# Pass-1 semaphore numbering in a hand-synchronised macaron block: counts shifted by one, with start-up increments on each engine

A Trainium2 kernel in raw Bass, reviewed for correctness before it was run.

## The reference

~~~python
import numpy as np
import jax
import jax.numpy as jnp
def _softmax(x, axis=-1):
    return jax.nn.softmax(x, axis=axis)
def _gelu(x):
    return jax.nn.gelu(x, approximate=True)
def _silu(x):
    return jax.nn.silu(x)
def _sigmoid(x):
    return jax.nn.sigmoid(x)
def _layernorm(x, axis=-1, eps=1e-05):
    m = jnp.mean(x, axis=axis, keepdims=True)
    v = jnp.var(x, axis=axis, keepdims=True)
    return (x - m) / jnp.sqrt(v + eps)
def _scatter_add(tgt, idx, src, axis=0):
    return tgt.at[idx].add(src)
def _segment_sum(src, seg, n):
    return jax.ops.segment_sum(src, seg, n)
kernel_name = 'mk_macaron_d1_jaxref_r8_278a5f'
def setup_inputs(seed: int=0):
    np.random.seed(seed)
    _w = jnp.asarray
    def _L0_attn_setup():
        import jax, jax.numpy as jnp
        import numpy as np
        B, S, D = (4, 256, 128)
        key = jax.random.key(seed)
        k1, k2, k3, k4 = jax.random.split(key, 4)
        x = jax.random.normal(k1, (B, S, D), dtype=jnp.float32)
        Qw = jax.random.normal(k2, (D, D), dtype=jnp.float32) / 40
        Kw = jax.random.normal(k3, (D, D), dtype=jnp.float32) / 40
        Vw = jax.random.normal(k4, (D, D), dtype=jnp.float32) / 40
        return {'x': x, 'Qw': Qw, 'Kw': Kw, 'Vw': Vw}
    _L0_attn_in = _L0_attn_setup()
    def _L0_ffn_setup():
        import jax, jax.numpy as jnp
        import numpy as np
        B, T, D = (2, 256, 128)
        DCD = 512
        RET = 128
        NEXP = 512
        NKEYS = 64
        H = 4
        KPH = 8
        key = jax.random.key(seed)
        ks = jax.random.split(key, 10)
        s = lambda k, shape, scale: jax.random.normal(k, shape, jnp.float32) * scale
        return {'hidden_states': jax.random.normal(ks[0], (B, T, D), jnp.float32), 'Wg': s(ks[1], (D, DCD), 0.02), 'bg': jnp.zeros((DCD,), jnp.float32), 'Wu': s(ks[2], (D, DCD), 0.02), 'bu': jnp.zeros((DCD,), jnp.float32), 'Wd': s(ks[3], (DCD, D), 0.02), 'bd': jnp.zeros((D,), jnp.float32), 'Wq': s(ks[4], (D, RET * H), 0.02), 'keys': s(ks[5], (H, NKEYS, 2, RET // 2), 0.02), 'down_embed': s(ks[6], (NEXP, D), 0.02), 'up_embed': s(ks[7], (NEXP, D), 0.02)}
    _L0_ffn_in = _L0_ffn_setup()
    _d = {'L0_attn_x': _L0_attn_in['x'], 'L0_attn_Qw': _L0_attn_in['Qw'], 'L0_attn_Kw': _L0_attn_in['Kw'], 'L0_attn_Vw': _L0_attn_in['Vw'], 'L0_ffn_Wg': _L0_ffn_in['Wg'], 'L0_ffn_bg': _L0_ffn_in['bg'], 'L0_ffn_Wu': _L0_ffn_in['Wu'], 'L0_ffn_bu': _L0_ffn_in['bu'], 'L0_ffn_Wd': _L0_ffn_in['Wd'], 'L0_ffn_bd': _L0_ffn_in['bd'], 'L0_ffn_Wq': _L0_ffn_in['Wq'], 'L0_ffn_keys': _L0_ffn_in['keys'], 'L0_ffn_down_embed': _L0_ffn_in['down_embed'], 'L0_ffn_up_embed': _L0_ffn_in['up_embed']}
    _x0 = _d['L0_attn_x']
    _d['L0_attn_x'] = jax.random.normal(jax.random.fold_in(jax.random.key(seed), 1), (8, 256, 128), dtype=_x0.dtype)
    del _x0
    return _d
def reference(L0_attn_x, L0_attn_Qw, L0_attn_Kw, L0_attn_Vw, L0_ffn_Wg, L0_ffn_bg, L0_ffn_Wu, L0_ffn_bu, L0_ffn_Wd, L0_ffn_bd, L0_ffn_Wq, L0_ffn_keys, L0_ffn_down_embed, L0_ffn_up_embed):
    def _L0_attn_ref(x, Qw, Kw, Vw):
        import jax, jax.numpy as jnp
        import numpy as np
        B, S, D = (4, 256, 128)
        Q = x @ Qw
        K = x @ Kw
        V = x @ Vw
        d = x.shape[-1]
        S_len = x.shape[-2]
        mask = jnp.where(jnp.tril(jnp.ones((S_len, S_len), dtype=x.dtype)) == 0, -jnp.inf, 0.0).astype(x.dtype)
        scores = jnp.einsum('bqd,bkd->bqk', Q, K) / jnp.sqrt(jnp.asarray(d, x.dtype))
        scores = scores + mask
        attn = jax.nn.softmax(scores, axis=-1)
        return jnp.einsum('bqk,bkd->bqd', attn, V)
    def _L0_ffn_ref(hidden_states, Wg, bg, Wu, bu, Wd, bd, Wq, keys, down_embed, up_embed):
        import jax, jax.numpy as jnp
        import numpy as np
        B, T, D = (2, 256, 128)
        DCD = 512
        RET = 128
        NEXP = 512
        NKEYS = 64
        H = 4
        KPH = 8
        b, t, d = hidden_states.shape
        q = (hidden_states @ Wq).reshape(b, t, 2, H, RET // 2)
        sim = jnp.einsum('btphn,hkpn->pbthk', q, keys)
        sc, ix = jax.lax.top_k(sim, KPH)
        sx, sy = (sc[0], sc[1])
        ixx, ixy = (ix[0], ix[1])
        all_sc = (sx[..., :, None] + sy[..., None, :]).reshape(b, t, H, KPH * KPH)
        all_ix = (ixx[..., :, None] * NKEYS + ixy[..., None, :]).reshape(b, t, H, KPH * KPH)
        scores, pk = jax.lax.top_k(all_sc, KPH)
        idx = jnp.take_along_axis(all_ix, pk, axis=-1)
        de = down_embed[idx]
        ue = up_embed[idx]
        w = jnp.einsum('btd,bthkd->bthk', hidden_states, de)
        w = jax.nn.silu(w) * jax.nn.softmax(scores, axis=-1)
        experts_states = jnp.einsum('bthk,bthkd->btd', w, ue)
        mlp = jax.nn.silu(hidden_states @ Wg + bg) * (hidden_states @ Wu + bu) @ Wd + bd
        return mlp + experts_states
    x = L0_attn_x
    x = x + 0.5 * _L0_ffn_ref(_layernorm(x, axis=-1), L0_ffn_Wg, L0_ffn_bg, L0_ffn_Wu, L0_ffn_bu, L0_ffn_Wd, L0_ffn_bd, L0_ffn_Wq, L0_ffn_keys, L0_ffn_down_embed, L0_ffn_up_embed)
    x = x + _L0_attn_ref(_layernorm(x, axis=-1), L0_attn_Qw, L0_attn_Kw, L0_attn_Vw)
    x = x + 0.5 * _L0_ffn_ref(_layernorm(x, axis=-1), L0_ffn_Wg, L0_ffn_bg, L0_ffn_Wu, L0_ffn_bu, L0_ffn_Wd, L0_ffn_bd, L0_ffn_Wq, L0_ffn_keys, L0_ffn_down_embed, L0_ffn_up_embed)
    return x
_drawn_inputs = setup_inputs
def setup_inputs(seed=0):
    import zlib
    import numpy as np
    out = dict(_drawn_inputs(seed))
    spreads = {'L0_ffn_bg': (0.0, 0.8), 'L0_ffn_bu': (0.0, 0.8), 'L0_ffn_bd': (0.0, 0.1)}
    factors = {'L0_attn_Qw': 8.0,
     'L0_attn_Kw': 8.0,
     'L0_ffn_Wg': 4.388,
     'L0_ffn_Wu': 4.323,
     'L0_ffn_Wd': 3.937,
     'L0_ffn_Wq': 8.0,
     'L0_ffn_keys': 8.0,
     'L0_ffn_down_embed': 6.953,
     'L0_ffn_up_embed': 7.623}
    for name, (base, spread) in spreads.items():
        noise = np.random.default_rng([zlib.crc32(name.encode()), seed]).standard_normal(out[name].shape)
        drawn = base * np.exp(spread * noise) if base else spread * noise
        out[name] = jnp.asarray(drawn.astype(out[name].dtype))
    for name, factor in factors.items():
        out[name] = (out[name] * factor).astype(out[name].dtype)
    return out
~~~

## The kernel before

This version passed the check below.

~~~python
import numpy as np
import concourse.bass as bass
from concourse import mybir
from contextlib import ExitStack
B, S, D = 8, 256, 128
P = 128
NJ = S // P
F = 512
NE = 512
H, NK, NQ, TOP = 4, 64, 64, 8
NX = NE // NK
FC = F // P
G = NJ * H
NC = 24
EPS = 1e-5
SCALE = float(D) ** -0.5
NEG = -1e30
def build(nc, x_d, qw_d, kw_d, vw_d, wg_d, bg_d, wu_d, bu_d, wd_d, bd_d, wq_d, keys_d, down_d, up_d, out_d):
    f32 = mybir.dt.float32
    ALU = mybir.AluOpType
    ACT = mybir.ActivationFunctionType
    AX = mybir.AxisListType
    ctx = ExitStack()
    with ctx:
        def sb(name, shape):
            return ctx.enter_context(nc.sbuf_tensor(name, shape, f32))
        def sem(name):
            return ctx.enter_context(nc.semaphore(name))
        def sems(name, *dims):
            if not dims:
                return sem(name)
            return [sems(f"{name}_{k}", *dims[1:]) for k in range(dims[0])]
        wg = sb("wg", [P, F]); wu = sb("wu", [P, F]); wq = sb("wq", [P, 2 * H * NQ])
        wd = sb("wd", [P, FC, D]); up = sb("up", [P, FC, D]); down = sb("down", [P, FC, D])
        keys = sb("keys", [NK, H, 2 * NQ])
        qw = sb("qw", [P, D]); kw = sb("kw", [P, D]); vw = sb("vw", [P, D])
        brow = sb("brow", [2 * FC, P]); bias = sb("bias", [P, 2 * FC]); bd = sb("bd", [1, D])
        ident = sb("ident", [P, P])
        ones = sb("ones", [1, P])
        half = sb("half", [P, NJ])
        causal = sb("causal", [P, 3 * P])
        wqT = sb("wqT", [NQ, 2 * H, D])
        keyT = sb("keyT", [NQ, 2 * H, NK])
        qwT = sb("qwT", [P, D]); kwT = sb("kwT", [P, D])
        router = sb("router", [P, 2 * H * NK])
        qk = sb("qk", [P, D])
        downT = sb("downT", [P, NE])
        xin = sb("xin", [P, NJ, D])
        x1 = sb("x1", [P, NJ, D])
        x2 = sb("x2", [P, NJ, D])
        x3 = sb("x3", [P, NJ, D])
        LN1, LNA, LN2 = 0, 1, 2
        stats = sb("stats", [P, 3, NJ, 6])
        mv = sb("mv", [P, 3, NJ, 2])
        vare = sb("vare", [P, 3, NJ])
        rstd = sb("rstd", [P, 3, NJ])
        hn = sb("hn", [P, 3, NJ, D])
        hT = sb("hT", [P, 3, S])
        sims = sb("sims", [P, 2, NJ, 2, H * NK])
        best = sb("best", [P, 2, 2, G, TOP])
        cand = sb("cand", [P, 2, G, NC])
        top = sb("top", [P, 2, G, TOP])
        dtop = sb("dtop", [P, 2, G, TOP])
        etop = sb("etop", [P, 2, G, TOP])
        zsum = sb("zsum", [P, 2, G])
        lnz = sb("lnz", [P, 2, G])
        nbias = sb("nbias", [P, 2, G])
        gate = sb("gate", [P, 2, FC, S])
        upv = sb("upv", [P, 2, FC, S])
        act = sb("act", [P, 2, FC, S])
        sproj = sb("sproj", [P, 2, FC, S])
        pair = sb("pair", [P, NJ, H, NX * NK])
        prob = sb("prob", [P, NJ, H, NX * NK])
        dense = sb("dense", [P, NJ, NE])
        mass = sb("mass", [P, 2, NJ])
        wT = sb("wT", [P, NJ, FC, P])
        tv = sb("tv", [P, 2 * S])
        sc = sb("sc", [P, 3 * P])
        mx = sb("mx", [P, NJ]); nmx = sb("nmx", [P, NJ])
        pr = sb("pr", [P, 3 * P]); rs = sb("rs", [P, NJ]); rinv = sb("rinv", [P, NJ])
        prT = sb("prT", [P, 3 * P])
        bank = [ctx.enter_context(nc.psum_tensor(f"bank{i}", [P, 512], f32)) for i in range(8)]
        SIM, MLP, ST, Y, AUX = 0, 2, 5, 6, 7
        s_ld = {n: sem("ld_" + n) for n in ("wg", "wu", "wq", "wd", "up", "down", "keys", "qk", "vw", "b", "bd")}
        s_zero = sem("zeroed"); s_const = sem("constants")
        s_tr = sems("weights_transposed", 4)
        s_trc = sems("weights_transposed_copied", 4)
        s_fold = sems("weights_folded", 2)
        s_foldc = sems("weights_folded_copied", 2)
        s_x = sem("x_loaded"); s_out = sem("x3_stored")
        s_stat = sems("ln_stats", 3, NJ); s_mv = sems("ln_mean_var", 3); s_vare = sems("ln_var_eps", 3)
        s_rstd = sems("ln_rstd", 3); s_hn = sems("ln_normalised", 3); s_hTp = sems("ln_transposed", 3)
        s_hT = sems("ln_transposed_copied", 3)
        s_simp = sems("sims_multiplied", 2, NJ); s_sim = sems("sims_copied", 2, NJ)
        s_best = sems("side_best", 2); s_cand = sems("candidates", 2); s_top = sems("pair_best", 2)
        s_dtop = sems("top_shifted", 2); s_etop = sems("top_exp", 2); s_z = sems("softmax_sum", 2)
        s_lnz = sems("softmax_ln", 2); s_nb = sems("softmax_bias", 2)
        s_mlpp = sems("mlp_multiplied", 2, 6); s_mlp = sems("mlp_copied", 2, 6)
        s_act = sems("act_ready", 2)
        s_pair = sems("pair_sums", 2, NJ); s_exp = sems("pair_exp", 2, NJ); s_mask = sems("pair_masked", 2, NJ)
        s_add = sems("heads_added_once", 2, NJ); s_dense = sems("heads_added", 2, NJ); s_fix = sems("last_row", 2, NJ)
        s_sT = sems("dense_transposed", 2, NJ); s_wT = sems("weights_ready", 2, NJ)
        s_y = sems("ffn_multiplied", 2, NJ); s_res = sems("ffn_added", 2, NJ)
        s_tvp = sem("att_tv_multiplied"); s_tv = sem("att_tv_copied"); s_scp = sem("att_scores")
        s_sc = sem("att_masked"); s_mx = sem("att_max"); s_nmx = sem("att_bias"); s_pr = sem("att_probs")
        s_prTp = sem("att_probs_transposed"); s_prT = sem("att_probs_copied"); s_o = sem("att_out")
        s_rinv = sem("att_rinv"); s_x2 = sem("att_added")
        block = ctx.enter_context(nc.Block())
        def wait(eng, s, v):
            if not (isinstance(v, int) and v <= 0):
                eng.wait_ge(s, v)
        def steps(eng, step):
            step(2, 1, 0, -1, True, False)
            with eng.Fori(1, B) as it:
                n = []
                for k in (2, 1, -1):
                    reg = eng.alloc_register(f"step_plus_{k}" if k > 0 else "step_before")
                    eng.reg_add(reg, it, k)
                    n.append(eng.snap(reg, donate=True))
                step(n[0], n[1], it, n[2], True, True)
            step(B + 2, B + 1, B, B - 1, False, True)
        def passes(n1, n0, nm, first, second):
            out = []
            if first:
                out.append((0, n1, n0, 1, nm))
            if second:
                out.append((1, n0, nm, 0, n1) if first else (1, n0, nm, 1, nm))
            return out
        @block.sync
        def _(sp):
            for name, dst, src in (("wq", wq[:, :], wq_d), ("down", down[:, :, :], down_d.rearrange("(c p) d -> p c d", p=P)),
                                   ("wg", wg[:, :], wg_d), ("wu", wu[:, :], wu_d),
                                   ("up", up[:, :, :], up_d.rearrange("(c p) d -> p c d", p=P))):
                sp.dma_start(dst, src).then_inc(s_ld[name], 16)
            sp.dma_start(bd[:, :], bd_d.rearrange("(o d) -> o d", o=1)).then_inc(s_ld["bd"], 16)
            def store(b, count):
                for j in range(NJ):
                    sp.wait_ge(s_res[1][j], count)
                sp.dma_start(out_d[b].rearrange("(j p) d -> p j d", p=P), x3[:, :, :]).then_inc(s_out, 16)
            def load(b, count):
                for j in range(NJ):
                    sp.wait_ge(s_res[0][j], count)
                sp.dma_start(xin[:, :, :], x_d[b].rearrange("(j p) d -> p j d", p=P)).then_inc(s_x, 16)
            load(1, 1)
            with sp.Fori(1, B - 1) as it:
                load(it + 1, it + 1)
                store(it - 1, it)
            load(B - 1, B)
            store(B - 2, B - 1)
            store(B - 1, B)
            sp.wait_ge(s_out, 16 * B)
        @block.gpsimd
        def _(pool):
            nc.gpsimd.memset(ident[:, :], 0.0).then_inc(s_zero, 1)
            nc.gpsimd.memset(causal[:, :], 0.0).then_inc(s_zero, 1)
            pool.wait_ge(s_zero, 2)
            nc.gpsimd.affine_select(out=ident[:, :], in_=ident[:, :], compare_op=ALU.not_equal, fill=1.0, base=0,
                                    pattern=[[-1, P]], channel_multiplier=1).then_inc(s_const, 1)
            for b in (0, 2):
                blk = causal[:, b * P:(b + 1) * P]
                nc.gpsimd.affine_select(out=blk, in_=blk, compare_op=ALU.is_ge, fill=NEG, base=0,
                                        pattern=[[-1, P]], channel_multiplier=1).then_inc(s_const, 1)
            nc.gpsimd.memset(half[:, :], -0.5).then_inc(s_const, 1)
            nc.gpsimd.memset(ones[:, :], 1.0).then_inc(s_const, 1)
            pool.wait_ge(s_const, 5)
            def power(ln, count):
                pool.wait_ge(s_vare[ln], count)
                nc.gpsimd.tensor_tensor(rstd[:, ln, :], vare[:, ln, :], half[:, :], ALU.pow).then_inc(s_rstd[ln], 1)
            power(LN1, 1)
            def product(s, cur, prev):
                wait(pool, s_y[s][NJ - 1], prev)
                for k in (0, 1, 4, 5):
                    pool.wait_ge(s_mlp[s][k], cur)
                nc.gpsimd.tensor_tensor(act[:, s], gate[:, s], upv[:, s], ALU.mult).then_inc(s_act[s], 1)
            def sums(s, cur, prev, o, left, j):
                pool.wait_ge(s_sim[s][j], cur)
                wait(pool, s_mask[o][j], left)
                simx = sims[:, s, j, 0].rearrange("p (h k) -> p h k", h=H)[:, :, 0:NX]
                simy = sims[:, s, j, 1].rearrange("p (h k) -> p h k", h=H)
                nc.gpsimd.tensor_tensor(pair[:, j].rearrange("p h (x y) -> p h x y", x=NX),
                                        simx.unsqueeze(3).to_broadcast([P, H, NX, NK]),
                                        simy.unsqueeze(2).to_broadcast([P, H, NX, NK]), ALU.add).then_inc(s_pair[s][j], 1)
            def step(n2, n1, n0, nm, first, second):
                ps = passes(n1, n0, nm, first, second)
                for s, cur, prev, o, left in ps[:1]:
                    sums(s, cur, prev, o, left, 0)
                    product(s, cur, prev)
                    sums(s, cur, prev, o, left, 1)
                for s, cur, prev, o, left in ps[1:]:
                    product(s, cur, prev)
                if first:
                    power(LNA, n1)
                for s, cur, prev, o, left in ps[1:]:
                    sums(s, cur, prev, o, left, 0)
                if first:
                    power(LN1, n2)
                for s, cur, prev, o, left in ps[1:]:
                    sums(s, cur, prev, o, left, 1)
                if first:
                    power(LN2, n1)
            steps(pool, step)
        @block.scalar
        def _(act_):
            act_.dma_start(xin[:, :, :], x_d[0].rearrange("(j p) d -> p j d", p=P)).then_inc(s_x, 16)
            act_.dma_start(keys[:, :, :], keys_d.rearrange("h k s n -> k h (s n)")).then_inc(s_ld["keys"], 16)
            act_.dma_start(qw[:, :], qw_d).then_inc(s_ld["qk"], 16)
            act_.dma_start(kw[:, :], kw_d).then_inc(s_ld["qk"], 16)
            act_.dma_start(brow[0:FC, :], bg_d.rearrange("(c p) -> c p", p=P)).then_inc(s_ld["b"], 16)
            act_.dma_start(brow[FC:2 * FC, :], bu_d.rearrange("(c p) -> c p", p=P)).then_inc(s_ld["b"], 16)
            act_.dma_start(vw[:, :], vw_d).then_inc(s_ld["vw"], 16)
            act_.dma_start(wd[:, :, :], wd_d.rearrange("(c p) d -> p c d", p=P)).then_inc(s_ld["wd"], 16)
            def copy_hT(ln, count):
                act_.wait_ge(s_hTp[ln], count)
                nc.scalar.copy(hT[:, ln], bank[AUX][:, 0:S]).then_inc(s_hT[ln], 1)
            copy_hT(LN1, 1)
            act_.wait_ge(s_tr[0], 1)
            nc.scalar.copy(wqT[:, 0:H].rearrange("p g d -> p (g d)"), bank[0][0:NQ, :]).then_inc(s_trc[0], 1)
            act_.wait_ge(s_tr[1], 1)
            nc.scalar.copy(wqT[:, H:2 * H].rearrange("p g d -> p (g d)"), bank[1][0:NQ, :]).then_inc(s_trc[0], 1)
            nc.scalar.copy(keyT[:, :, :].rearrange("p g k -> p (g k)"), bank[2][0:NQ, :]).then_inc(s_trc[0], 1)
            act_.wait_ge(s_tr[2], 1)
            nc.scalar.copy(downT[:, :], bank[3][:, :]).then_inc(s_trc[1], 1)
            act_.wait_ge(s_fold[0], 1)
            nc.scalar.copy(router[:, :], bank[4][:, :]).then_inc(s_foldc[0], 1)
            act_.wait_ge(s_tr[3], 1)
            nc.scalar.copy(qwT[:, :], bank[5][:, 0:D]).then_inc(s_trc[2], 1)
            nc.scalar.copy(kwT[:, :], bank[5][:, D:2 * D]).then_inc(s_trc[2], 1)
            nc.scalar.copy(bias[:, :], bank[5][:, 2 * D:2 * D + 2 * FC]).then_inc(s_trc[3], 1)
            act_.wait_ge(s_trc[3], 1)
            act_.wait_ge(s_fold[1], 1)
            nc.scalar.copy(qk[:, :], bank[6][:, 0:D]).then_inc(s_foldc[1], 1)
            def hidden(s, cur, prev):
                for j in range(NJ):
                    act_.wait_ge(s_simp[s][j], cur)
                    wait(act_, s_pair[s][j], prev)
                    wait(act_, s_best[s], prev)
                    nc.scalar.copy(sims[:, s, j].rearrange("p a k -> p (a k)"), bank[SIM + j][:, :]).then_inc(s_sim[s][j], 1)
                wait(act_, s_act[s], prev)
                for k in range(6):
                    act_.wait_ge(s_mlpp[s][k], cur)
                    b = bank[MLP + k % 3]
                    if k in (2, 3):
                        for j in range(NJ):
                            wait(act_, s_wT[s][j], prev)
                        c = 2 * (k - 2)
                        ins = nc.scalar.activation(sproj[:, s, c:c + 2].rearrange("p c t -> p (c t)"), b[:, :], ACT.Silu)
                    else:
                        dst, func, b0, c0 = (gate, ACT.Silu, 0, 2 * k) if k < 2 else (upv, ACT.Identity, FC, 2 * (k - 4))
                        for i in range(2):
                            ins = nc.scalar.activation(dst[:, s, c0 + i], b[:, i * S:(i + 1) * S], func,
                                                       bias=bias[:, b0 + c0 + i:b0 + c0 + i + 1])
                    ins.then_inc(s_mlp[s][k], 1)
            def normaliser(s, cur):
                act_.wait_ge(s_dtop[s], cur)
                nc.scalar.activation(etop[:, s], dtop[:, s], ACT.Exp).then_inc(s_etop[s], 1)
                act_.wait_ge(s_z[s], cur)
                nc.scalar.activation(lnz[:, s], zsum[:, s], ACT.Ln).then_inc(s_lnz[s], 1)
            def exps(s, cur, prev, o, left, j):
                act_.wait_ge(s_nb[s], cur)
                act_.wait_ge(s_pair[s][j], cur)
                wait(act_, s_dense[o][j], left)
                for h in range(H):
                    ins = nc.scalar.activation(prob[:, j, h], pair[:, j, h], ACT.Exp,
                                               bias=nbias[:, s, j * H + h:j * H + h + 1])
                ins.then_inc(s_exp[s][j], 1)
            def step(n2, n1, n0, nm, first, second):
                ps = passes(n1, n0, nm, first, second)
                for s, cur, prev, o, left in ps:
                    if s == 1:
                        copy_hT(LN2, cur)
                    hidden(s, cur, prev)
                for s, cur, prev, o, left in ps:
                    normaliser(s, cur)
                for j in range(NJ):
                    exps(*ps[0], j)
                for p_ in ps[1:]:
                    exps(*p_, 0)
                if first:
                    copy_hT(LNA, n1)
                    act_.wait_ge(s_tvp, n1)
                    nc.scalar.copy(tv[:, :], bank[AUX][:, :]).then_inc(s_tv, 1)
                if first:
                    act_.wait_ge(s_nmx, n1)
                    act_.wait_ge(s_sc, n1)
                    nc.scalar.activation(pr[:, 0:P], sc[:, 0:P], ACT.Exp, bias=nmx[:, 0:1], scale=SCALE,
                                         accum_out=rs[:, 0:1])
                    nc.scalar.activation(pr[:, P:3 * P], sc[:, P:3 * P], ACT.Exp, bias=nmx[:, 1:2], scale=SCALE,
                                         accum_out=rs[:, 1:2]).then_inc(s_pr, 1)
                for p_ in ps[1:]:
                    exps(*p_, 1)
                if first:
                    copy_hT(LN1, n2)
                    act_.wait_ge(s_prTp, n1)
                    nc.scalar.copy(prT[:, :], bank[AUX][:, 0:3 * P]).then_inc(s_prT, 1)
            steps(act_, step)
        @block.vector
        def _(dve):
            src_of = {LN1: xin, LNA: x1, LN2: x2}
            def statistics(ln, count, j):
                nc.vector.bn_stats(stats[:, ln, j], src_of[ln][:, j]).then_inc(s_stat[ln][j], 1)
            def variance(ln, count, before):
                for j in range(NJ):
                    static_wait()
                    dve.wait_ge(s_stat[ln][j], count)
                    ins = nc.vector.bn_aggr(mv[:, ln, j], stats[:, ln, j])
                ins.then_inc(s_mv[ln], 1)
                dve.wait_ge(s_mv[ln], count)
                wait(dve, s_rstd[ln], before)
                nc.vector.tensor_scalar_add(vare[:, ln, :], mv[:, ln, :, 1], EPS).then_inc(s_vare[ln], 1)
            def normalise(ln, count, before):
                dve.wait_ge(s_rstd[ln], count)
                wait(dve, s_hTp[ln], before)
                for j in range(NJ):
                    ins = nc.vector.tensor_scalar(hn[:, ln, j], src_of[ln][:, j], mv[:, ln, j, 0:1],
                                                  rstd[:, ln, j:j + 1], ALU.subtract, ALU.mult)
                ins.then_inc(s_hn[ln], 1)
            def static_wait():
                dve.wait_ge(s_const, 5)
            dve.wait_ge(s_x, 16)
            for j in range(NJ):
                statistics(LN1, 1, j)
            variance(LN1, 1, 0)
            normalise(LN1, 1, 0)
            def search(s, cur):
                for j in range(NJ):
                    static_wait()
                    dve.wait_ge(s_sim[s][j], cur)
                    for side in range(2):
                        for h in range(H):
                            ins = nc.vector.max(best[:, s, side, j * H + h], sims[:, s, j, side, h * NK:(h + 1) * NK])
                ins.then_inc(s_best[s], 1)
                dve.wait_ge(s_best[s], cur)
                bx, by = best[:, s, 0], best[:, s, 1]
                nc.vector.tensor_tensor(cand[:, s, :, 0:8], bx[:, :, 0:1].to_broadcast([P, G, 8]), by, ALU.add)
                nc.vector.tensor_tensor(cand[:, s, :, 8:20].rearrange("p g (a b) -> p g a b", a=3),
                                        bx[:, :, 1:4].unsqueeze(3).to_broadcast([P, G, 3, 4]),
                                        by[:, :, 0:4].unsqueeze(2).to_broadcast([P, G, 3, 4]), ALU.add)
                nc.vector.tensor_tensor(cand[:, s, :, 20:24], bx[:, :, 4:8], by[:, :, 0:1].to_broadcast([P, G, 4]),
                                        ALU.add).then_inc(s_cand[s], 1)
                static_wait()
                dve.wait_ge(s_cand[s], cur)
                for g in range(G):
                    ins = nc.vector.max(top[:, s, g], cand[:, s, g])
                ins.then_inc(s_top[s], 1)
                dve.wait_ge(s_top[s], cur)
                nc.vector.tensor_tensor(dtop[:, s], top[:, s], top[:, s, :, 0:1].to_broadcast([P, G, TOP]),
                                        ALU.subtract).then_inc(s_dtop[s], 1)
            def softmax_sum(s, cur):
                dve.wait_ge(s_etop[s], cur)
                nc.vector.tensor_reduce(zsum[:, s], etop[:, s], AX.X, ALU.add).then_inc(s_z[s], 1)
            def softmax_bias(s, cur):
                dve.wait_ge(s_lnz[s], cur)
                nc.vector.scalar_tensor_tensor(out=nbias[:, s], in0=top[:, s, :, 0], scalar=-1.0, in1=lnz[:, s],
                                               op0=ALU.mult, op1=ALU.subtract).then_inc(s_nb[s], 1)
            def choose(s, cur, prev, o, left, j):
                dve.wait_ge(s_exp[s][j], cur)
                for h in range(H):
                    ins = nc.vector.scalar_tensor_tensor(out=prob[:, j, h], in0=pair[:, j, h],
                                                         scalar=top[:, s, j * H + h, TOP - 1:TOP], in1=prob[:, j, h],
                                                         op0=ALU.is_ge, op1=ALU.mult)
                ins.then_inc(s_mask[s][j], 1)
                dve.wait_ge(s_mask[s][j], cur)
                nc.vector.tensor_tensor(prob[:, j, 0:2], prob[:, j, 0:2], prob[:, j, 2:4], ALU.add).then_inc(s_add[s][j], 1)
                dve.wait_ge(s_add[s][j], cur)
                wait(dve, s_sT[o][j], left)
                nc.vector.scalar_tensor_tensor(out=dense[:, j], in0=prob[:, j, 0], scalar=1.0, in1=prob[:, j, 1],
                                               op0=ALU.mult, op1=ALU.add,
                                               accum_out=mass[:, s, j:j + 1]).then_inc(s_dense[s][j], 1)
                dve.wait_ge(s_dense[s][j], cur)
                nc.vector.tensor_scalar(dense[:, j, NE - 1:NE], dense[:, j, NE - 1:NE], mass[:, s, j:j + 1], float(H),
                                        ALU.subtract, ALU.add).then_inc(s_fix[s][j], 1)
            def weigh(s, cur, prev, o, left, j):
                dve.wait_ge(s_sT[s][j], cur)
                dve.wait_ge(s_mlp[s][3], cur)
                wait(dve, s_y[o][j], left)
                nc.vector.tensor_tensor(wT[:, j], bank[ST][:, :].rearrange("p (c t) -> p c t", c=FC),
                                        sproj[:, s, :, j * P:(j + 1) * P], ALU.mult).then_inc(s_wT[s][j], 1)
            def residual(s, cur, j):
                dve.wait_ge(s_y[s][j], cur)
                src, dst = (xin, x1) if s == 0 else (x2, x3)
                nc.vector.scalar_tensor_tensor(out=dst[:, j], in0=bank[Y][:, 0:D], scalar=0.5, in1=src[:, j],
                                               op0=ALU.mult, op1=ALU.add).then_inc(s_res[s][j], 1)
            def step(n2, n1, n0, nm, first, second):
                ps = passes(n1, n0, nm, first, second)
                if second:
                    normalise(LN2, n0, nm)
                for s, cur, prev, o, left in ps:
                    search(s, cur)
                for s, cur, prev, o, left in ps:
                    softmax_sum(s, cur)
                for s, cur, prev, o, left in ps:
                    softmax_bias(s, cur)
                p0 = ps[0]
                s, cur = p0[0], p0[1]
                if s == 1:
                    for j in range(NJ):
                        if j == 0:
                            dve.wait_ge(s_out, 16 * (B - 1))
                        choose(*p0, j)
                        weigh(*p0, j)
                        residual(s, cur, j)
                    return
                choose(*p0, 0)
                weigh(*p0, 0)
                wait(dve, s_x2, n0)
                choose(*p0, 1)
                residual(s, cur, 0)
                weigh(*p0, 1)
                dve.wait_ge(s_res[0][0], n1)
                statistics(LNA, n1, 0)
                residual(s, cur, 1)
                dve.wait_ge(s_res[0][1], n1)
                statistics(LNA, n1, 1)
                variance(LNA, n1, n0)
                if second:
                    choose(*ps[1], 0)
                normalise(LNA, n1, n0)
                if second:
                    weigh(*ps[1], 0)
                dve.wait_ge(s_scp, n1)
                nc.vector.tensor_tensor(sc[:, :], bank[AUX][:, 0:3 * P], causal[:, :], ALU.add).then_inc(s_sc, 1)
                dve.wait_ge(s_sc, n1)
                nc.vector.reduce_max(mx[:, 0:1], sc[:, 0:P], AX.X)
                nc.vector.reduce_max(mx[:, 1:2], sc[:, P:3 * P], AX.X).then_inc(s_mx, 1)
                dve.wait_ge(s_mx, n1)
                nc.vector.tensor_scalar(nmx[:, :], mx[:, :], -SCALE, None, ALU.mult).then_inc(s_nmx, 1)
                if second:
                    dve.wait_ge(s_out, nm * 16)
                    residual(1, n0, 0)
                dve.wait_ge(s_x, n2 * 16)
                for j in range(NJ):
                    statistics(LN1, n2, j)
                variance(LN1, n2, n1)
                if second:
                    choose(*ps[1], 1)
                normalise(LN1, n2, n1)
                dve.wait_ge(s_pr, n1)
                nc.vector.reciprocal(rinv[:, :], rs[:, :]).then_inc(s_rinv, 1)
                if second:
                    weigh(*ps[1], 1)
                    residual(1, n0, 1)
                    dve.wait_ge(s_res[1][1], n0)
                dve.wait_ge(s_rinv, n1)
                dve.wait_ge(s_o, n1)
                for j in range(NJ):
                    ins = nc.vector.scalar_tensor_tensor(out=x2[:, j], in0=bank[AUX][:, j * P:(j + 1) * P],
                                                         scalar=rinv[:, j:j + 1], in1=x1[:, j],
                                                         op0=ALU.mult, op1=ALU.add)
                ins.then_inc(s_x2, 1)
                dve.wait_ge(s_x2, n1)
                for j in range(NJ):
                    statistics(LN2, n1, j)
                variance(LN2, n1, n0)
            steps(dve, step)
        @block.tensor
        def _(pe):
            mm, tr = nc.tensor.matmul, nc.tensor.transpose
            def transpose_h(ln, count):
                pe.wait_ge(s_hn[ln], count)
                for j in range(NJ):
                    ins = tr(bank[AUX][:, j * P:(j + 1) * P], hn[:, ln, j], ident[:, :])
                ins.then_inc(s_hTp[ln], 1)
            pe.wait_ge(s_const, 5)
            transpose_h(LN1, 1)
            pe.wait_ge(s_ld["wq"], 16)
            for g in range(2 * H):
                ins = tr(bank[g // H][0:NQ, (g % H) * D:(g % H + 1) * D], wq[:, g * NQ:(g + 1) * NQ], ident[:, :])
                if g % H == H - 1 and g < H:
                    ins.then_inc(s_tr[0], 1)
            pe.wait_ge(s_ld["keys"], 16)
            for side in range(2):
                for h in range(H):
                    g = side * H + h
                    ins = tr(bank[2][0:NQ, g * NK:(g + 1) * NK], keys[:, h, side * NQ:(side + 1) * NQ],
                             ident[0:NK, 0:NK])
            ins.then_inc(s_tr[1], 1)
            pe.wait_ge(s_ld["down"], 16)
            for c in range(FC):
                ins = tr(bank[3][:, c * P:(c + 1) * P], down[:, c], ident[:, :])
            ins.then_inc(s_tr[2], 1)
            pe.wait_ge(s_trc[0], 3)
            for g in range(2 * H):
                ins = mm(bank[4][:, g * NK:(g + 1) * NK], wqT[:, g], keyT[:, g], start=True, stop=True)
            ins.then_inc(s_fold[0], 1)
            pe.wait_ge(s_ld["qk"], 32)
            tr(bank[5][:, 0:D], qw[:, :], ident[:, :])
            tr(bank[5][:, D:2 * D], kw[:, :], ident[:, :])
            pe.wait_ge(s_ld["b"], 32)
            tr(bank[5][:, 2 * D:2 * D + 2 * FC], brow[:, :], ident[0:2 * FC, 0:2 * FC]).then_inc(s_tr[3], 1)
            pe.wait_ge(s_trc[2], 2)
            mm(bank[6][:, 0:D], qwT[:, :], kwT[:, :], start=True, stop=True).then_inc(s_fold[1], 1)
            pe.wait_ge(s_foldc[0], 1)
            pe.wait_ge(s_trc[1], 1)
            pe.wait_ge(s_foldc[1], 1)
            for name in ("wg", "wu", "vw", "wd", "up", "bd"):
                pe.wait_ge(s_ld[name], 16)
            def hidden(s, cur, prev, o, left):
                ln = LN1 if s == 0 else LN2
                pe.wait_ge(s_hT[ln], cur)
                for j in range(NJ):
                    wait(pe, s_sim[o][j], left)
                    mm(bank[SIM + j][:, :], hT[:, ln, j * P:(j + 1) * P], router[:, :], start=True,
                       stop=True).then_inc(s_simp[s][j], 1)
                for k in range(6):
                    if k < 3:
                        wait(pe, s_mlp[o][k + 3], left)
                    else:
                        pe.wait_ge(s_mlp[s][k - 3], cur)
                    w = (wg, downT, wu)[k // 2]
                    for i in range(2):
                        c = 2 * (k % 2) + i
                        ins = mm(bank[MLP + k % 3][:, i * S:(i + 1) * S], w[:, c * P:(c + 1) * P], hT[:, ln], start=True,
                                 stop=True)
                    ins.then_inc(s_mlpp[s][k], 1)
            def turn(s, cur, prev, o, left, j):
                pe.wait_ge(s_fix[s][j], cur)
                if j == 0:
                    wait(pe, s_wT[o][NJ - 1], left)
                else:
                    pe.wait_ge(s_wT[s][j - 1], cur)
                for c in range(FC):
                    ins = tr(bank[ST][:, c * P:(c + 1) * P], dense[:, j, c * P:(c + 1) * P], ident[:, :])
                ins.then_inc(s_sT[s][j], 1)
            def output(s, cur, prev, o, left, j):
                if j == 0:
                    wait(pe, s_res[o][NJ - 1], left)
                else:
                    pe.wait_ge(s_res[s][j - 1], cur)
                pe.wait_ge(s_act[s], cur)
                y = bank[Y][:, 0:D]
                mm(y, ones[:, :], bd[:, :], start=True, stop=False)
                for c in range(FC):
                    mm(y, act[:, s, c, j * P:(j + 1) * P], wd[:, c], start=False, stop=False)
                pe.wait_ge(s_wT[s][j], cur)
                for c in range(FC):
                    ins = mm(y, wT[:, j, c], up[:, c], start=False, stop=c == FC - 1)
                ins.then_inc(s_y[s][j], 1)
            def step(n2, n1, n0, nm, first, second):
                ps = passes(n1, n0, nm, first, second)
                for p_ in ps:
                    if p_[0] == 1:
                        transpose_h(LN2, n0)
                    hidden(*p_)
                p0 = ps[0]
                for j in range(NJ):
                    turn(*p0, j)
                    output(*p0, j)
                if not first:
                    return
                transpose_h(LNA, n1)
                pe.wait_ge(s_hT[LNA], n1)
                mm(bank[AUX][:, 0:S], qk[:, :], hT[:, LNA], start=True, stop=True)
                for j in range(NJ):
                    ins = mm(bank[AUX][:, S + j * P:S + (j + 1) * P], hT[:, LNA, j * P:(j + 1) * P], vw[:, :],
                             start=True, stop=True)
                ins.then_inc(s_tvp, 1)
                pe.wait_ge(s_tv, n1)
                mm(bank[AUX][:, 0:P], tv[:, 0:P], hT[:, LNA, 0:P], start=True, stop=True)
                mm(bank[AUX][:, P:3 * P], tv[:, P:2 * P], hT[:, LNA], start=True, stop=True).then_inc(s_scp, 1)
                if second:
                    turn(*ps[1], 0)
                    output(*ps[1], 0)
                pe.wait_ge(s_sc, n1)
                transpose_h(LN1, n2)
                if second:
                    turn(*ps[1], 1)
                    output(*ps[1], 1)
                pe.wait_ge(s_hT[LN1], n2)
                pe.wait_ge(s_pr, n1)
                for b in range(3):
                    ins = tr(bank[AUX][:, b * P:(b + 1) * P], pr[:, b * P:(b + 1) * P], ident[:, :])
                ins.then_inc(s_prTp, 1)
                pe.wait_ge(s_prT, n1)
                o = bank[AUX]
                mm(o[:, 0:D], prT[:, 0:P], tv[:, S:S + D], start=True, stop=True)
                mm(o[:, D:2 * D], prT[:, P:2 * P], tv[:, S:S + D], start=True, stop=False)
                mm(o[:, D:2 * D], prT[:, 2 * P:3 * P], tv[:, S + D:S + 2 * D], start=False, stop=True).then_inc(s_o, 1)
            steps(pe, step)
_INS = ["L0_attn_x", "L0_attn_Qw", "L0_attn_Kw", "L0_attn_Vw", "L0_ffn_Wg", "L0_ffn_bg", "L0_ffn_Wu", "L0_ffn_bu",
        "L0_ffn_Wd", "L0_ffn_bd", "L0_ffn_Wq", "L0_ffn_keys", "L0_ffn_down_embed", "L0_ffn_up_embed"]
def kernel(**inputs):
    import concourse.bacc as bacc
    from concourse.bass_utils import run_bass_kernel_spmd
    nc = bacc.Bacc("TRN2", target_bir_lowering=False, num_devices=1)
    arrays, args = {}, []
    for name in _INS:
        a = np.ascontiguousarray(inputs[name])
        arrays["in_" + name] = a
        args.append(nc.dram_tensor("in_" + name, a.shape, mybir.dt.from_np(a.dtype), kind="ExternalInput").ap())
    args.append(nc.dram_tensor("out_x", (B, S, D), mybir.dt.float32, kind="ExternalOutput").ap())
    build(nc, *args)
    r = run_bass_kernel_spmd(nc, [arrays], core_ids=[0])
    return r.results[0]["out_x"]
~~~

## The change

The pipelined loop runs pass 0 of one batch beside pass 1 of the batch before it, so pass-1 semaphores used to lag and the loop kept an extra register holding the step minus one. Each engine now credits the pass-1 semaphores it owns with one increment before the first step, as though a pass 1 had already run there. Both passes can then use the same counts `n1` and `n0`, and the `nm` register and its arithmetic go away. The store semaphore gets the same treatment with a credit of 16.

~~~diff
--- before.py
+++ after.py
@@ -109,24 +109,28 @@
         def wait(eng, s, v):
             if not (isinstance(v, int) and v <= 0):
                 eng.wait_ge(s, v)
         def steps(eng, step):
-            step(2, 1, 0, -1, True, False)
+            step(2, 1, 0, True, False)
             with eng.Fori(1, B) as it:
                 n = []
-                for k in (2, 1, -1):
-                    reg = eng.alloc_register(f"step_plus_{k}" if k > 0 else "step_before")
+                for k in (2, 1):
+                    reg = eng.alloc_register(f"step_plus_{k}")
                     eng.reg_add(reg, it, k)
                     n.append(eng.snap(reg, donate=True))
-                step(n[0], n[1], it, n[2], True, True)
-            step(B + 2, B + 1, B, B - 1, False, True)
-        def passes(n1, n0, nm, first, second):
+                step(n[0], n[1], it, True, True)
+            step(B + 2, B + 1, B, False, True)
+        def passes(n1, n0, first, second):
             out = []
             if first:
-                out.append((0, n1, n0, 1, nm))
+                out.append((0, n1, n0, 1, n0))
             if second:
-                out.append((1, n0, nm, 0, n1) if first else (1, n0, nm, 1, nm))
+                out.append((1, n1, n0, 0, n1) if first else (1, n1, n0, 1, n0))
             return out
+        def skip_pass_1(eng, *lists):
+            for s in lists:
+                for x in s if isinstance(s, list) else [s]:
+                    eng.sem_inc(x, 1)
         @block.sync
         def _(sp):
             for name, dst, src in (("wq", wq[:, :], wq_d), ("down", down[:, :, :], down_d.rearrange("(c p) d -> p c d", p=P)),
                                    ("wg", wg[:, :], wg_d), ("wu", wu[:, :], wu_d),
@@ -140,16 +144,17 @@
             def load(b, count):
                 for j in range(NJ):
                     sp.wait_ge(s_res[0][j], count)
                 sp.dma_start(xin[:, :, :], x_d[b].rearrange("(j p) d -> p j d", p=P)).then_inc(s_x, 16)
+            sp.sem_inc(s_out, 16)
             load(1, 1)
             with sp.Fori(1, B - 1) as it:
                 load(it + 1, it + 1)
-                store(it - 1, it)
+                store(it - 1, it + 1)
             load(B - 1, B)
-            store(B - 2, B - 1)
-            store(B - 1, B)
-            sp.wait_ge(s_out, 16 * B)
+            store(B - 2, B)
+            store(B - 1, B + 1)
+            sp.wait_ge(s_out, 16 * (B + 1))
         @block.gpsimd
         def _(pool):
             nc.gpsimd.memset(ident[:, :], 0.0).then_inc(s_zero, 1)
             nc.gpsimd.memset(causal[:, :], 0.0).then_inc(s_zero, 1)
@@ -166,8 +171,9 @@
             def power(ln, count):
                 pool.wait_ge(s_vare[ln], count)
                 nc.gpsimd.tensor_tensor(rstd[:, ln, :], vare[:, ln, :], half[:, :], ALU.pow).then_inc(s_rstd[ln], 1)
             power(LN1, 1)
+            skip_pass_1(pool, s_pair[1], s_act[1])
             def product(s, cur, prev):
                 wait(pool, s_y[s][NJ - 1], prev)
                 for k in (0, 1, 4, 5):
                     pool.wait_ge(s_mlp[s][k], cur)
@@ -179,10 +185,10 @@
                 simy = sims[:, s, j, 1].rearrange("p (h k) -> p h k", h=H)
                 nc.gpsimd.tensor_tensor(pair[:, j].rearrange("p h (x y) -> p h x y", x=NX),
                                         simx.unsqueeze(3).to_broadcast([P, H, NX, NK]),
                                         simy.unsqueeze(2).to_broadcast([P, H, NX, NK]), ALU.add).then_inc(s_pair[s][j], 1)
-            def step(n2, n1, n0, nm, first, second):
-                ps = passes(n1, n0, nm, first, second)
+            def step(n2, n1, n0, first, second):
+                ps = passes(n1, n0, first, second)
                 for s, cur, prev, o, left in ps[:1]:
                     sums(s, cur, prev, o, left, 0)
                     product(s, cur, prev)
                     sums(s, cur, prev, o, left, 1)
@@ -262,10 +268,10 @@
                 for h in range(H):
                     ins = nc.scalar.activation(prob[:, j, h], pair[:, j, h], ACT.Exp,
                                                bias=nbias[:, s, j * H + h:j * H + h + 1])
                 ins.then_inc(s_exp[s][j], 1)
-            def step(n2, n1, n0, nm, first, second):
-                ps = passes(n1, n0, nm, first, second)
+            def step(n2, n1, n0, first, second):
+                ps = passes(n1, n0, first, second)
                 for s, cur, prev, o, left in ps:
                     if s == 1:
                         copy_hT(LN2, cur)
                     hidden(s, cur, prev)
@@ -291,8 +297,9 @@
                 if first:
                     copy_hT(LN1, n2)
                     act_.wait_ge(s_prTp, n1)
                     nc.scalar.copy(prT[:, :], bank[AUX][:, 0:3 * P]).then_inc(s_prT, 1)
+            skip_pass_1(act_, s_hT[LN2], s_sim[1], s_mlp[1], s_etop[1], s_lnz[1], s_exp[1])
             steps(act_, step)
         @block.vector
         def _(dve):
             src_of = {LN1: xin, LNA: x1, LN2: x2}
@@ -379,12 +386,12 @@
                 dve.wait_ge(s_y[s][j], cur)
                 src, dst = (xin, x1) if s == 0 else (x2, x3)
                 nc.vector.scalar_tensor_tensor(out=dst[:, j], in0=bank[Y][:, 0:D], scalar=0.5, in1=src[:, j],
                                                op0=ALU.mult, op1=ALU.add).then_inc(s_res[s][j], 1)
-            def step(n2, n1, n0, nm, first, second):
-                ps = passes(n1, n0, nm, first, second)
-                if second:
-                    normalise(LN2, n0, nm)
+            def step(n2, n1, n0, first, second):
+                ps = passes(n1, n0, first, second)
+                if second:
+                    normalise(LN2, n0, n0)
                 for s, cur, prev, o, left in ps:
                     search(s, cur)
                 for s, cur, prev, o, left in ps:
                     softmax_sum(s, cur)
@@ -394,9 +401,9 @@
                 s, cur = p0[0], p0[1]
                 if s == 1:
                     for j in range(NJ):
                         if j == 0:
-                            dve.wait_ge(s_out, 16 * (B - 1))
+                            dve.wait_ge(s_out, 16 * n0)
                         choose(*p0, j)
                         weigh(*p0, j)
                         residual(s, cur, j)
                     return
@@ -424,10 +431,10 @@
                 nc.vector.reduce_max(mx[:, 1:2], sc[:, P:3 * P], AX.X).then_inc(s_mx, 1)
                 dve.wait_ge(s_mx, n1)
                 nc.vector.tensor_scalar(nmx[:, :], mx[:, :], -SCALE, None, ALU.mult).then_inc(s_nmx, 1)
                 if second:
-                    dve.wait_ge(s_out, nm * 16)
-                    residual(1, n0, 0)
+                    dve.wait_ge(s_out, n0 * 16)
+                    residual(1, n1, 0)
                 dve.wait_ge(s_x, n2 * 16)
                 for j in range(NJ):
                     statistics(LN1, n2, j)
                 variance(LN1, n2, n1)
@@ -437,10 +444,10 @@
                 dve.wait_ge(s_pr, n1)
                 nc.vector.reciprocal(rinv[:, :], rs[:, :]).then_inc(s_rinv, 1)
                 if second:
                     weigh(*ps[1], 1)
-                    residual(1, n0, 1)
-                    dve.wait_ge(s_res[1][1], n0)
+                    residual(1, n1, 1)
+                    dve.wait_ge(s_res[1][1], n1)
                 dve.wait_ge(s_rinv, n1)
                 dve.wait_ge(s_o, n1)
                 for j in range(NJ):
                     ins = nc.vector.scalar_tensor_tensor(out=x2[:, j], in0=bank[AUX][:, j * P:(j + 1) * P],
@@ -450,8 +457,10 @@
                 dve.wait_ge(s_x2, n1)
                 for j in range(NJ):
                     statistics(LN2, n1, j)
                 variance(LN2, n1, n0)
+            skip_pass_1(dve, s_hn[LN2], s_best[1], s_cand[1], s_top[1], s_dtop[1], s_z[1], s_nb[1], s_mask[1], s_add[1],
+                        s_dense[1], s_fix[1], s_wT[1], s_res[1])
             steps(dve, step)
         @block.tensor
         def _(pe):
             mm, tr = nc.tensor.matmul, nc.tensor.transpose
@@ -534,13 +543,13 @@
                 pe.wait_ge(s_wT[s][j], cur)
                 for c in range(FC):
                     ins = mm(y, wT[:, j, c], up[:, c], start=False, stop=c == FC - 1)
                 ins.then_inc(s_y[s][j], 1)
-            def step(n2, n1, n0, nm, first, second):
-                ps = passes(n1, n0, nm, first, second)
+            def step(n2, n1, n0, first, second):
+                ps = passes(n1, n0, first, second)
                 for p_ in ps:
                     if p_[0] == 1:
-                        transpose_h(LN2, n0)
+                        transpose_h(LN2, n1)
                     hidden(*p_)
                 p0 = ps[0]
                 for j in range(NJ):
                     turn(*p0, j)
@@ -574,8 +583,9 @@
                 o = bank[AUX]
                 mm(o[:, 0:D], prT[:, 0:P], tv[:, S:S + D], start=True, stop=True)
                 mm(o[:, D:2 * D], prT[:, P:2 * P], tv[:, S:S + D], start=True, stop=False)
                 mm(o[:, D:2 * D], prT[:, 2 * P:3 * P], tv[:, S + D:S + 2 * D], start=False, stop=True).then_inc(s_o, 1)
+            skip_pass_1(pe, s_hTp[LN2], s_simp[1], s_mlpp[1], s_sT[1], s_y[1])
             steps(pe, step)
 _INS = ["L0_attn_x", "L0_attn_Qw", "L0_attn_Kw", "L0_attn_Vw", "L0_ffn_Wg", "L0_ffn_bg", "L0_ffn_Wu", "L0_ffn_bu",
         "L0_ffn_Wd", "L0_ffn_bd", "L0_ffn_Wq", "L0_ffn_keys", "L0_ffn_down_embed", "L0_ffn_up_embed"]
 def kernel(**inputs):
~~~

## The check

The check is the build for the chip, then a run in the instruction-level simulator with its race detector on. The run must end, and the outputs must be finite and agree with the reference within bounds. The ways it can end:

A. it passes
B. a data race: two accesses to the same memory (SBUF, PSUM or DRAM) that nothing orders, a PSUM bank conflict among them
C. a semaphore race: a wait that different increments can meet, or an increment or clear that is not ordered with a wait and can change what the wait sees
D. deadlock or hang: instructions wait on each other for ever, whether the build finds the cycle, the simulator stops, or the run times out
E. NaN or inf turns up in an output or on the way
F. wrong values: finite, but they differ from the reference by more than the check allows
G. a read of memory that was never written or still holds another tile's data, or an access out of bounds
H. the build refuses the kernel: no space, an operand or instruction that the hardware rules do not allow, or a check of the builder such as low-precision accumulation
I. the chip stops the program with an error

## The review, before the run

The change should be a pure renumbering. Every wait on a pass-1 semaphore must rise by exactly one, and each such semaphore must receive exactly one credit, from the engine that later increments it. Data movement, shapes, banks and numerics are untouched, so the audit is about counts.

**Credits against semaphores.** These indexed families carry a pass index.
- Pool increments `s_pair` and `s_act`, and credits both.
- ScalarE increments `s_sim`, `s_mlp`, `s_etop`, `s_lnz`, `s_exp`, and credits all five plus `s_hT[LN2]`.
- VectorE increments `s_best`, `s_cand`, `s_top`, `s_dtop`, `s_z`, `s_nb`, `s_mask`, `s_add`, `s_dense`, `s_fix`, `s_wT`, `s_res`, and credits all twelve plus `s_hn[LN2]`.
- TensorE increments `s_simp`, `s_mlpp`, `s_sT`, `s_y`, and credits all four plus `s_hTp[LN2]`.

That is all 23 families. `skip_pass_1` walks lists, so all six `s_mlp[1]` entries, all six `s_mlpp[1]` entries and both `j` entries elsewhere are credited.

**LN2 semaphores left unshifted.** `s_stat`, `s_mv`, `s_vare` and `s_rstd` for LN2 get no credit. Their waits keep the old numbers: `variance(LN2, n1, n0)`, `power(LN2, n1)`, and the first argument of `normalise(LN2, n0, n0)`. The second argument of that call waits on `s_hTp[LN2]`, which is credited, and moved from `nm` to `n0`. `transpose_h(LN2, n1)` and `copy_hT(LN2, cur)` moved up by one. This mixed call is the easiest place to slip, and it is consistent.

**Step 0.** `passes(1, 0, True, False)` gives `(0, 1, 0, 1, 0)`. The zero waits are dropped by `wait`, as -1 was before.

**Trip 1.** Pass 0 has `left` = 1 on pass-1 semaphores, met by the credits. Pass 1 is `(1, 2, 1, 0, 1)`: `prev` 1 is the credit and `cur` 2 is the credit plus the first real increment.

**Last step.** This is `(1, 9, 8, 1, 8)`. `s_hn[LN2]` reaches 1 + 7 + 1 = 9. `s_hTp[LN2]` stands at 1 + 7 = 8 when `normalise` needs 8. `s_rstd[LN2]` reaches 8 without a credit.

**Stores.** `s_out` starts at 16. In trip t VectorE waits for 16t, meaning the credit plus t-1 stores, so batch t-2 has left `x3` before it is overwritten. The last step waits for 128 = 16 + 7·16. `store(it - 1, it + 1)`, `store(B - 2, B)` and `store(B - 1, B + 1)` match the credited `s_res[1]`. The final wait is 144 = 16 + 8·16. Loads wait on `s_res[0]`, which has no credit and is unchanged.

**Ambiguous waits.** A credit could cause trouble if a wait for 1 could race the next increment and nothing ordered that increment after the credit.
- `s_best[1]` guards the `sims` copies, and `search` raises it only after both copies have signalled `s_sim[1]`.
- `s_wT[1]` guards `sproj`, and `weigh` first waits on `s_mlp[1][3]`.
- `s_y[1]` guards `act`, and `output` needs `s_act[1]`.
- TensorE's `s_wT[1][1]` and `s_res[1][1]` waits precede its own transposes and matmuls that lead to those increments.
- A store cannot supply VectorE's first 16, since it needs `s_res[1]` at 2, which follows that wait.

Each credit precedes the real increments in the same engine's program, so their order is fixed. No engine waits for a pass-1 credit before giving its own, so start-up cannot deadlock.

**Leftovers.** No use of `nm` survives. `n0 * 16` now multiplies the loop value `it`, where a snapped register was multiplied before. SyncE already does arithmetic on such a value.

**Least trusted place.** `sp.sem_inc(s_out, 16)` puts a non-DMA increment on a DMA semaphore. The Trainium skill's "DMA: Bandwidth & Descriptors" advises a dedicated semaphore that is zero at first DMA use. The credit is a whole 16, issued by SyncE before any store, and only one store is in flight at a time. The counts therefore stay unambiguous, and what remains is whether a builder check objects.

A 0.87, B 0.02, C 0.04, D 0.03, E 0.005, F 0.01, G 0.005, H 0.015, I 0.005

Forecast: A

## The result

The version passed the check.

## Which parts matter

Each of these was run through the same check:

- the change without its part at lines 147 to 170 (from `store(it - 1, it)`) of the kernel before: deadlocked ("DeadlockException: Deadlock detected! / simulate(): machine quiescent with 37 timeline(s) still parked — deadlock: /   core 0 I-1100: parked on DeviceAcquire { device: Engine { engine: PE, component: WAIT_STAGE }, role: OTHER, parts: DeviceParts { mask: 65535, mode: 0 } }")

## Why

The change keeps the kernel's order and moves numbers. Each pass-1 wait rises by one, and each pass-1 semaphore gets one increment from `skip_pass_1` before `steps` begins. Every wait then has the same number of real increments behind it as in the earlier version, which passed.

**Pool's credits.** The run with a part left out restored lines 147 to 170 of the kernel before. That span holds the store counts, the final `s_out` wait and the place of `skip_pass_1(pool, s_pair[1], s_act[1])`. It deadlocked. The message names a TensorE instruction in its wait stage but no semaphore, so the chain below is read from the code.

In trip 1, ScalarE's `hidden(1, 2, 1)` comes to `wait(act_, s_pair[s][j], prev)` and needs `s_pair[1][0]` at 1. Only Pool's `sums` for pass 1 can raise it. That call stands after `product(1, 2, 1)` in Pool's code, and `product` waits for `s_mlp[1][0]` at 2. ScalarE raises that semaphore later in the same `hidden`, after the wait where it stands. ScalarE and Pool therefore wait on each other. TensorE then stops at `pe.wait_ge(s_mlp[s][k - 3], cur)`. With the credit, `s_pair[1][0]` starts at 1 and the chain opens.

**LN2.** `s_rstd[LN2]` has no credit and `s_hTp[LN2]` has one, so `normalise(LN2, n0, n0)` mixes two numberings. In trip t the first wait needs t real increments. The second needs t, which is the credit plus t - 1 transposes. With `n1` as the first argument, trip 1 would wait for `s_rstd[LN2]` at 2. Pool raises it only after `variance(LN2, n1, n0)` at the end of that same VectorE step, so the run would hang. Not run.

**The output buffer.** `dve.wait_ge(s_out, n0 * 16)` in trip t needs the 16 credit and t - 1 finished stores before `x3` is overwritten. `store(it - 1, it + 1)` waits for `s_res[1]` at t + 1, the credit and t real results. With the old count, `store(0, 1)` would accept the credit as a result and could read `x3` before it was written. Not run alone.

The run with the part left out does not test this. SyncE meets `load(it + 1, it + 1)` first. That needs `s_res[0]` at 2, and VectorE is held before it by `search(1, 2)`, which waits for `s_sim[1]`.

**The end.** `sp.wait_ge(s_out, 16 * (B + 1))` is 144, the credit and eight stores. The old 128 would be met with one store still to finish. Not run alone.

**What is open.** No run leaves out the credits of ScalarE, VectorE or TensorE, the `s_out` credit, or the LN2 counts. The pass shows they agree together; that each is needed rests on the code.

## On a chip

The simulator pass leaves open how a chip treats `sp.sem_inc(s_out, 16)` on a semaphore that stores later raise: the Trainium skill's "DMA: Bandwidth & Descriptors" asks for a dedicated semaphore that must be 0 at first DMA use, and this one stands at 16. The code makes the credit a full 16 ahead of the first store and keeps one store in flight, but no chip run is shown.

## The review in hindsight

The forecast was right. The deciding step was the list of increments by owner: 23 pass-indexed families plus `s_hn`, `s_hTp` and `s_hT` for LN2, set against the `skip_pass_1` calls, with the uncredited LN2 semaphores kept apart. Working trip 1 and the last step with numbers, such as `s_hn[LN2]` at 9 and `s_rstd[LN2]` at 8, closed the mixed call `normalise(LN2, n0, n0)`.

The review's trip-1 line, "`prev` 1 is the credit", covers the wait that Pool's missing credit leaves unmet: `wait(act_, s_pair[s][j], prev)`. The review did not say what a missing credit would do there, which the run with the part left out answers. The tuple on that line has a slip: `passes` gives `(1, 2, 1, 0, 2)` for pass 1 in trip 1, since `left` is `n1`. The forecast did not turn on it.

It gave its least trust to `sp.sem_inc(s_out, 16)`. The build and simulator accepted it, and the review had already shown that the counts stay unambiguous.

## What to carry to other kernels

When semaphore counts are renumbered by a start-up credit, list every semaphore of the family by the engine that raises it and match each to one credit, or to waits left at their old counts. A credit on a semaphore that DMAs raise, as on `s_out` here, does not meet the rule of 0 at first DMA use that the Trainium skill's "DMA: Bandwidth & Descriptors" states; the build and simulator accepted it for these SyncE stores, and no chip run here covers it. Then work the first trip and the last step with numbers, above all where one call waits on a credited and an uncredited semaphore. A missing credit can close a cycle on the first pipelined trip, as the run without Pool's credits and the new store counts did. A deadlock can also hide a second slip further on, so one such run does not test every line it restores.
